# A change to a kernel

A Trainium2 kernel in raw Bass. Each change is traced through the code before it is run; then its result is given, and at the end why.

## The inputs

From the reference program:

~~~python
kernel_name = 'mk_gnn_preln_d2_gnn_r8_6b074a'
~~~

The reference program's inputs, by name, type and shape:

~~~text
x: float32 [1250, 512]
src: int32 [21250]
dst: int32 [21250]
edge_attr_128: float32 [21250, 128]
L0_gnn_Wl0: float32 [512, 512]
L0_gnn_bl0: float32 [512]
L0_gnn_Wr0: float32 [512, 512]
L0_gnn_Wl1: float32 [512, 512]
L0_gnn_bl1: float32 [512]
L0_gnn_Wr1: float32 [512, 512]
L1_gnn_W1: float32 [512, 640]
L1_gnn_b1: float32 [512]
L1_gnn_W2: float32 [512, 512]
L1_gnn_b2: float32 [512]
L1_gnn_W_ih: float32 [1536, 512]
L1_gnn_W_hh: float32 [1536, 512]
L1_gnn_b_ih: float32 [1536]
L1_gnn_b_hh: float32 [1536]
L1_gnn_gamma: float32 [512]
L1_gnn_beta: float32 [512]
L1_gnn_run_mean: float32 [512]
L1_gnn_run_var: float32 [512]
~~~

## The kernel

This version passes the check below. Parts that the changes do not touch are left out, as marked.

~~~python
import concourse.bass as bass
from concourse import mybir
from contextlib import ExitStack
P = 128
N = 1250
D = 512
ED = 128
E = 21250
NT = -(-N // P)
NP = NT * P
LAST = N - (NT - 1) * P
KC = D // P
ET = -(-E // P)
FULL = E // P
TAIL = E - FULL * P
TC = 172
ROWS2 = ET - P
EPS = 1e-5
NG = 14
GT = 12
GP = GT // 2
NPAIR = -(-ET // 2)
NQUAD = -(-NPAIR // 2)
PAIRS_OF = [min(GP, NPAIR - g * GP) for g in range(NG)]
def tiles_of(n):
    return min(2, ET - 2 * n)
def gathers_of(b):
    return sum(16 * tiles_of(n) for n in range(b, NPAIR, GB))
BASE_MAX = NP - P
NW = 10
GA = 3
MA = FULL // GA
NA = MA + 1
AW = 32
NWA = NP // AW
A_MAX = NP - AW
TRIPLE_OF = [range(GA * g, min(GA * (g + 1), FULL)) for g in range(NA)]
RB = 4
GENERAL_AT = 20
U_AT = 64
GB = 5
EB = 4
MB = 3
QB = 3
JOBS = [("Wl0", k) for k in range(KC)]
# ... lines 46 to 49 left out
FIRST_H = KC
PHASE_A = len(JOBS)
# ... lines 52 to 71 left out
JOB = {name: i for i, name in enumerate(JOBS)}
LN_CHUNKS = [(0, NT), (0, NT - 2), (NT - 2, NT)]
STAGED = ["Wl0", "Wr0", "Wl1", "Wr1", "W1a", "W2", "hh_r", "ih_r", "ih_n", "hh_n", "ih_z", "hh_z"]
LAST_JOB = {w: JOB[(w, KC - 1)] for w in STAGED}
LAST_JOB["W1a"] = JOB[("W1b", 0)]
SLOT = {"Wl0": "A", "Wr0": "B", "Wl1": "A", "Wr1": "B", "W1a": "A", "W1b": "E", "W2": "B", "hh_r": "A",
        "ih_r": "C", "ih_n": "B", "hh_n": "A", "ih_z": "C", "hh_z": "B"}
def build_gnn(nc, x, src, dst, edge_attr, Wl0, bl0, Wr0, Wl1, bl1, Wr1, W1, b1, W2, b2, W_ih, W_hh,
              b_ih, b_hh, gamma, beta, run_mean, run_var, out, p_table, h_stash, xh_stash):
    f32, f32r, f16, i32 = mybir.dt.float32, mybir.dt.float32r, mybir.dt.float16, mybir.dt.int32
    ALU, ACT, AX = mybir.AluOpType, mybir.ActivationFunctionType, mybir.AxisListType
# ... lines 83 to 86 left out
    with ExitStack() as ctx:
        KB = 1024
        top = [nc.sbuf_base + (-nc.sbuf_base) % 32]
        def region(nbytes):
            at = top[0]
            top[0] += nbytes
            assert top[0] <= nc.sbuf_usable_end, (top[0], nc.sbuf_usable_end)
            return at
        class Part:
            def __init__(self, start, nbytes):
                self.at, self.end = start, start + nbytes
            def __call__(self, name, shape, dt):
                size = mybir.dt.size(dt)
                for s in shape[1:]:
                    size *= s
                size += (-size) % 32
                t = nc.alloc_sbuf_tensor_at(name, shape, dt, offset=self.at)
                self.at += size
                assert self.at <= self.end, (name, self.at - self.end)
                return t
        def part(nbytes):
            return Part(region(nbytes), nbytes)
        misc = part(13 * KB + KB // 4 + 320)
        ident = misc("ident", [P, P], f32)
        iota = misc("iota", [P, P], f32)
        srcI = misc("srcI", [P, TC], i32)
        dstF = misc("dstF", [P, TC], f32)
        tab = misc("tab", [1, 96], i32)
        ones1 = misc("ones1", [P, 1], f32)
        cnt = misc("cnt", [P, NT], f32)
        rcnt = misc("rcnt", [P, NT], f32)
        bn6 = misc("bn6", [P, NT, 6], f32)
        mv = misc("mv", [P, NT, 2], f32)
        ln = misc("ln", [P, 6, NT], f32)
        rstd = misc("rstd", [P, NT], f32)
        shift = misc("shift", [P, NT], f32)
        w1b_at = misc.at
        W1b_hi = misc("W1b_hi", [P, D], f32r)
        W1b_lo = misc("W1b_lo", [P, D], f32r)
        ring = Part(w1b_at, 4 * KB)
        hot_b = [ring(f"hot_b{j}", [P, P], f16) for j in range(RB)]
        hot_k = [ring(f"hot_k{j}", [P, NT * AW], f16) for j in range(RB)]
        W1b_done = Part(w1b_at, 4 * KB)
        bin_b = W1b_done("bin_b", [P, D], f32)
        bhn_b = W1b_done("bhn_b", [P, D], f32)
        b2col = misc("b2col", [P, KC], f32)
        base_b = misc("base_b", [P, NG], f32)
        dstR = misc("dstR", [P, NG * GT], f32)
        keys = misc("keys", [P, NG * GT], f32)
        window = misc("window", [P, NW], f32)
        tab2 = misc("tab2", [1, 32], i32)
        sums = misc("sums", [P, 3, NT], f32)
        feat = part(40 * KB)
        feat_at = feat.at
        hT_hi = feat("hT_hi", [P, NT, D], f32r)
        hT_lo = feat("hT_lo", [P, NT, D], f32r)
        x1 = Part(feat_at, 20 * KB)("x1", [P, NT, D], f32)
        slots = part(32 * KB)
        slot = {s: (slots(f"slot{s}_hi", [P, KC, D], f32r), slots(f"slot{s}_lo", [P, KC, D], f32r))
                for s in "AB"}
        slot["E"] = (W1b_hi, W1b_lo)
        stage = part(10 * KB)("stage", [P, KC, D + ED], f32)
        asum = [stage[:, j, D:D + ED] for j in range(2)]
        big = region(70 * KB)
        sage = Part(big, 70 * KB)
        at_at = sage.at
        AT = sage("AT", [P, NT, NP], f32)
        AT_r = Part(at_at, 50 * KB)("AT_r", [P, NT, NP], f32r)
        u_at = sage.at
        u_hi = sage("u_hi", [P, NT, D], f32r)
        u_all = Part(u_at, 20 * KB)("u_all", [P, NT, D], f32)
        rows = Part(feat_at, 40 * KB)
        dst_i = rows("dst_i", [P, 2, P], i32)
        src_i = rows("src_i", [P, 2, P], i32)
        real_i = rows("real_i", [P, P], i32)
        dst_f = rows("dst_f", [P, 2, P], f32)
        src_f = rows("src_f", [P, 2, P], f32)
        real_f = rows("real_f", [P, P], f32)
        ends = rows("ends", [P, 4], f32)
        ends_w = rows("ends_w", [P, 4, P], f32)
        gends = rows("gends", [P, 4, NG], f32)
        gline = rows("gline", [P, 4], f32)
        from_b = rows("from_b", [P, NG], f32)
        block_i = rows("block_i", [P, 2, P], i32)
        block_f = rows("block_f", [P, 2, P], f32)
        place_f = rows("place_f", [P, 2, P], f32)
        key_f = rows("key_f", [P, 2, P], f32)
        away = rows("away", [P, 4, TC], f32)
        keyW = rows("keyW", [P, TC], f32)
        reach = rows("reach", [P, 5, NA + 1], f32)
        narrow = rows("narrow", [P, 4], f32)
        line = rows("line", [1, 3, ET], f32)
        ordered = rows("ordered", [1, 4], f32)
        def inside(at, nbytes):
            return Part(big + int(at * KB), int(nbytes * KB))
        before = inside(0, 20)
        h2 = before("h2", [P, NT, D], f32)
        m_hi = [inside(8 * j, 4)(f"m_hi{j}", [P, 2 * D], f32r) for j in range(MB)]
        m_lo = [inside(8 * j + 4, 4)(f"m_lo{j}", [P, 2 * D], f32r) for j in range(MB)]
        Racc = inside(24, 22)("Racc", [P, KC, NP], f32)
        edge = inside(44, 26)
        ea = [edge(f"ea{j}", [P, 2, ED], f32) for j in range(EB)]
        eaT_hi = [edge(f"eaT_hi{j}", [P, 4 * P], f32r) for j in range(2)]
        eaT_lo = [edge(f"eaT_lo{j}", [P, 4 * P], f32r) for j in range(2)]
        hot = [edge(f"hot{j}", [P, 2 * P], f32r) for j in range(MB)]
        apart = edge("apart", [P, 2 * P], f32)
        Rtmp = [edge(f"Rtmp{j}", [P, D], f32) for j in range(2)]
        ones_f = edge("ones_f", [P, P], f32)
        diag = [edge(f"diag{j}", [P, P], f32) for j in range(2)]
        RT_lo = inside(0, 20)("RT_lo", [P, KC, NP], f32r)
        RT_hi = inside(46, 20)("RT_hi", [P, KC, NP], f32r)
        in_ta = inside(20, 4)
        ta = [in_ta(f"ta{j}", [P, D], f32) for j in range(2)]
# ... lines 200 to 202 left out
        tc = [gru("tc0", [P, D], f32), inside(66, 2)("tc1", [P, D], f32)]
        xs = part(20 * KB)
        x_at = xs.at
        xt = xs("xt", [P, NT, D], f32)
        u_lo = Part(x_at, 20 * KB)("u_lo", [P, NT, D], f32r)
        rn = Part(x_at, 20 * KB)("rn", [P, NT, D], f32)
        in_xs = Part(x_at, 20 * KB)
        gathered = [in_xs(f"gathered{j}", [P, 2 * D], f32) for j in range(GB)]
        tmps = part(12 * KB)
        tmp_at = tmps.at
        va = [tmps(f"va{j}", [P, D], f32) for j in range(2)]
# ... lines 214 to 216 left out
        za = [tmps(f"za{j}", [P, D], f32) for j in range(2)]
        keyed = Part(za_at, 4 * KB)
        iota16 = keyed("iota16", [P, NT * AW], f16)
        placeF = keyed("placeF", [P, TC], f32)
# ... lines 221 to 224 left out
        one_k = keyed("one_k", [P, NT * AW], f16)
        cntb = Part(ht_at, 5 * KB)("cntb", [P, NP], f32)
        gates = Part(tmp_at, 12 * KB)
        td = [gates(f"td{j}", [P, D], f32) for j in range(2)]
        te = [gates(f"te{j}", [P, D], f32) for j in range(2)]
        tf = [gates(f"tf{j}", [P, D], f32) for j in range(2)]
        bias = part(10 * KB)
        bias_at = bias.at
        bl0_b = bias("bl0_b", [P, D], f32)
# ... lines 234 to 236 left out
        B_b = bias("B_b", [P, D], f32)
        sage_done = Part(bias_at, 4 * KB)
        br_b = sage_done("br_b", [P, D], f32)
        bz_b = sage_done("bz_b", [P, D], f32)
        ps = ctx.enter_context(nc.psum_tensor("ps", [P, 8 * D], f32))
        bank = [ps[:, b * D:(b + 1) * D] for b in range(8)]
        psT = [bank[6], bank[7]]
        psO = bank[4][:, 0:NT * AW]
        psG = [bank[2][:, 0:NT * AW], bank[3][:, 0:NT * AW]]
        psQ = [ps[:, 2 * j * D:2 * (j + 1) * D] for j in range(QB)]
        psR, psE = bank[6], bank[7]
        names = """idx_zero idx_loaded x_loaded const at_zero ends_made rows_made tables ends_bcast
# ... lines 249 to 251 left out
            h2_made p_done p_made xh_made h_stored xh_stored bias_loaded bias_sqrt
            u_lo u_whole sums_made
            racc_zero passed gate again R_all RT_hi RT_lo diag_made cntb_done cntb_out agg_done agg_f agg_hi agg_lo
            r_done r_sum r_made n_done n_hn n_mul n_bias n_sum n_made z_done z_sum z_gate z_diff z_mul
            z_base z_out dve_chain pool_chain gate_bias n_bias_loaded""".split()
        S = {n: ctx.enter_context(nc.semaphore("s_" + n)) for n in names}
        of_edges = "keys_made ea_T ea_hi ea_lo q_done m_in m_hi m_lo apart_made hot_made summed R_out R_T R_added".split()
        S.update((n, ctx.enter_context(nc.semaphore("s_" + n))) for n in of_edges)
        ea_loaded = [ctx.enter_context(nc.semaphore(f"s_ea_loaded{j}")) for j in range(EB)]
        p_gathered = [ctx.enter_context(nc.semaphore(f"s_p_gathered{j}")) for j in range(GB)]
        x_again = [ctx.enter_context(nc.semaphore(f"s_x_again{j}")) for j in range(2)]
        p_stored = [ctx.enter_context(nc.semaphore(f"s_p_stored{j}")) for j in range(2)]
        edge_range = range(S[of_edges[0]].num, ea_loaded[EB - 1].num + 1)
        h_loaded = [ctx.enter_context(nc.semaphore(f"s_h_loaded{j}")) for j in range(2)]
        xh_loaded = [ctx.enter_context(nc.semaphore(f"s_xh_loaded{j}")) for j in range(2)]
        out_stored = [ctx.enter_context(nc.semaphore(f"s_out_stored{j}")) for j in range(2)]
        block = ctx.enter_context(nc.Block())
        def general_rounds(eng):
            eng.wait_ge(S["tab_ready"], 1)
            return (eng.value_load(tab[0:1, 64:65], min_val=1, max_val=NWA),
                    eng.value_load(tab[0:1, 65:66], min_val=1, max_val=ET))
        def passes(eng):
            eng.wait_ge(S["tab2_ready"], 1)
            return eng.value_load(tab2[0:1, 0:1], min_val=1, max_val=NW)
        @block.sync
        def _(sp):
            sp.wait_ge(S["idx_zero"], 2)
            for t, a in ((dst_i, dst), (src_i, src)):
                sp.dma_start(t[:, 0, :], a[0:P * P].rearrange("(t p) -> t p", p=P)).then_inc(S["idx_loaded"], 16)
                sp.dma_start(t[0:FULL - P, 1, :], a[P * P:FULL * P].rearrange("(t p) -> t p", p=P))\
                  .then_inc(S["idx_loaded"], 16)
            sp.dma_start(dst_i[FULL - P:FULL - P + 1, 1, P - TAIL:P], dst[FULL * P:E].unsqueeze(0))\
              .then_inc(S["idx_loaded"], 16)
            sp.dma_start(src_i[FULL - P:FULL - P + 1, 1, :], src[E - P:E].unsqueeze(0)).then_inc(S["idx_loaded"], 16)
            sp.dma_start(real_i[0:FULL - P, :], dst[P * P:FULL * P].rearrange("(t p) -> t p", p=P))\
              .then_inc(S["idx_loaded"], 16)
            sp.dma_start(real_i[FULL - P:FULL - P + 1, :], dst[E - P:E].unsqueeze(0)).then_inc(S["idx_loaded"], 16)
            def stage_weights(w):
                if STAGED.index(w):
                    sp.wait_ge(S["tr_pe"], LAST_JOB[STAGED[STAGED.index(w) - 1]] + 1)
                rows_of = weight_rows[w]
                sp.dma_start(stage[:, :, 0:rows_of.shape[1]], rows_of.rearrange("(b p) k -> p b k", p=P))\
                  .then_inc(S["staged"], 16)
# ... lines 295 to 348 left out
        def _(pool):
            chain = [0]
            def link(ins):
                chain[0] += 1
                ins.then_inc(S["pool_chain"], 1)
                pool.wait_ge(S["pool_chain"], chain[0])
# ... lines 355 to 364 left out
            pool.memset(ones1[:, :], 1.0).then_inc(S["const"], 1)
            pool.memset(AT[:, :, :], 0.0).then_inc(S["at_zero"], 1)
            pool.iota(iota[:, :], pattern=[[1, P]], base=0, channel_multiplier=0,
                      allow_small_or_imprecise_dtypes=True)
# ... lines 369 to 410 left out
        def _(act):
# ... lines 412 to 416 left out
            def ln_root(k):
                act.wait_ge(S["ln_stats"], k + 1)
                a, b = LN_CHUNKS[k]
                act.activation(ln[:, 1, a:b], ln[:, 0, a:b], ACT.Sqrt).then_inc(S["ln_sqrt"], 1)
            def hi_part(name, k):
                j = JOB[(name, k)]
                act.wait_ge(S["tr_pe"], j + 1)
                if name in ("h", "g", "h2"):
                    o = hT_hi[:, k, :]
                elif name == "W1b":
                    o = W1b_hi[:, :]
                else:
                    o = slot[SLOT[name]][0][:, k, :]
                i = psT[j % 2][:, :]
                act.activation(o, i, ACT.Copy).then_inc(S["tr_hi"], 1)
# ... lines 432 to 445 left out
            def make_h(c):
                if c < 2:
                    act.wait_ge(S["ln_ready"], 1)
                else:
                    act.wait_ge(S["tr_pe"], JOB[("h", c - 2)] + 1)
                act.activation(ht[c % 2][:, :], xt[:, c, :], ACT.Relu, bias=shift[:, c:c + 1],
                               scale=rstd[:, c:c + 1]).then_inc(S["h_made"], 1)
# ... lines 453 to 463 left out
            def u_out(layer, n):
                act.wait_ge(S["u_done"], layer * NT + n + 1)
                act.activation(u_hi[:, n, :], bank[n % 2], ACT.Copy).then_inc(S["u_out"], 1)
            for n in range(NT):
                u_out(0, n)
# ... lines 469 to 482 left out
            def reload_x(n):
                act.dma_start(ht[n % 2][0:P if n < NT - 1 else LAST, :], x[n * P:min((n + 1) * P, N), :])\
                   .then_inc(x_again[n % 2], 16)
# ... lines 486 to 498 left out
            def make_h2(n):
                act.activation(h2[:, n, :], x1[:, n, :], ACT.Relu, bias=shift[:, n:n + 1],
                               scale=rstd[:, n:n + 1]).then_inc(S["h2_made"], 1)
            def store_p(n):
                act.wait_ge(S["p_made"], n + 1)
                act.dma_start(p_table[n * P:(n + 1) * P, :], va[n % 2][:, :]).then_inc(p_stored[n % 2], 16)
            def hi_of_edges(q):
                w = P * min(4, ET - 4 * q)
                act.wait_ge(S["ea_T"], q + 1)
                if q >= 2:
                    act.wait_ge(S["q_done"], 2 * q - 2)
                act.activation(eaT_hi[q % 2][:, 0:w], psE[:, 0:w], ACT.Copy).then_inc(S["ea_hi"], 1)
            def relu_messages(n):
                act.wait_ge(S["m_in"], n + 1)
                if n >= MB:
                    act.wait_ge(S["summed"], n - MB + 1)
                w = D * tiles_of(n)
                act.activation(m_hi[n % MB][:, 0:w], psQ[n % QB][:, 0:w], ACT.Relu).then_inc(S["m_hi"], 1)
            def distances(n):
                if n:
                    act.wait_ge(S["hot_made"], n)
                for j in range(tiles_of(n)):
                    act.activation(apart[:, j * P:(j + 1) * P], iota[:, :], ACT.Abs,
                                   bias=dstR[:, 2 * n + j:2 * n + j + 1], scale=-1.0).then_inc(S["apart_made"], 1)
            def one_hot(n):
                act.wait_ge(S["apart_made"], min(2 * (n + 1), ET))
                w = P * tiles_of(n)
                act.activation(hot[n % MB][:, 0:w], apart[:, 0:w], ACT.Relu, bias=1.0, scale=-1.0)\
                   .then_inc(S["hot_made"], 1)
            def take_window(g):
                act.wait_ge(S["summed"], min(GP * (g + 1), NPAIR))
                if g >= 2:
                    act.wait_ge(S["R_T"], g - 1)
                act.activation(Rtmp[g % 2][:, :], psR, ACT.Copy).then_inc(S["R_out"], 1)
# ... lines 533 to 572 left out
            for i in range(6):
                nb, half = i // 2, i % 2
                w = min(D, NP - nb * D)
                act.activation(RT_hi[:, 2 * half:2 * half + 2, nb * D:nb * D + w],
                               Racc[:, 2 * half:2 * half + 2, nb * D:nb * D + w], ACT.Copy).then_inc(S["RT_hi"], 1)
            for i in range(3 * KC):
                nb, oc = i // KC, i % KC
                act.wait_ge(S["agg_f"], i + 1)
                act.wait_ge(S["agg_done"], KC * (nb + 1))
                w = min(D, NP - nb * D)
                act.activation(RT_hi[:, oc, nb * D:nb * D + w], ta[i % 2][:, 0:w], ACT.Copy).then_inc(S["agg_hi"], 1)
                if i == 3:
# ... lines 585 to 612 left out
        def _(dve):
            chain = [0]
            def link(ins):
                chain[0] += 1
                ins.then_inc(S["dve_chain"], 1)
                dve.wait_ge(S["dve_chain"], chain[0])
            dve.wait_ge(S["idx_loaded"], 16 * 8)
            dve.tensor_copy(real_f[0:ROWS2, :], real_i[0:ROWS2, :])
            link(dve.tensor_copy(dst_f[:, :, :], dst_i[:, :, :]))
            dve.tensor_reduce(ends[:, 0:1], dst_f[:, 0, :], AX.X, ALU.min)
            dve.tensor_reduce(ends[:, 1:2], dst_f[:, 0, :], AX.X, ALU.max)
            dve.tensor_reduce(ends[0:ROWS2, 2:3], real_f[0:ROWS2, :], AX.X, ALU.min)
            link(dve.tensor_reduce(ends[0:ROWS2, 3:4], real_f[0:ROWS2, :], AX.X, ALU.max))
            dve.tensor_copy(ends_w[:, 0:2, :], ends[:, 0:2].unsqueeze(2).to_broadcast([P, 2, P]))
            dve.tensor_copy(ends_w[0:ROWS2, 2:4, :], ends[0:ROWS2, 2:4].unsqueeze(2).to_broadcast([ROWS2, 2, P]))\
# ... lines 628 to 634 left out
            dve.wait_ge(S["ends_bcast"], 1)
            for k, op in ((0, ALU.min), (1, ALU.max)):
                t = psT[1][:, k * 256:k * 256 + ET]
                dve.tensor_reduce(reach[:, k, 0:MA], t[:, 0:GA * MA].rearrange("p (g t) -> p g t", t=GA), AX.X, op)
                link(dve.tensor_copy(reach[:, k, MA:MA + 2], t[:, GA * MA:ET]))
            link(dve.tensor_scalar(reach[:, 2, :], reach[:, 0, :], float(A_MAX), None, ALU.min))
            link(dve.tensor_tensor(reach[:, 3, :], reach[:, 1, :], reach[:, 2, :], ALU.subtract))
            link(dve.tensor_reduce(narrow[:, 0:1], reach[:, 3, :], AX.X, ALU.max))
            link(dve.tensor_scalar(narrow[:, 1:2], narrow[:, 0:1], float(AW - 1), None, ALU.is_le))
            dve.tensor_scalar(narrow[:, 2:3], narrow[:, 1:2], -8192.0, 8191.0, ALU.mult, ALU.add)
            link(dve.tensor_scalar(narrow[:, 3:4], reach[:, 2, NA:NA + 1], narrow[:, 1:2], None, ALU.mult))
            link(dve.tensor_scalar(reach[:, 4, :], reach[:, 2, :], narrow[:, 2:3], None, ALU.add))
            dve.wait_ge(S["tables"], 1)
            dve.wait_ge(S["const"], 2)
            dve.tensor_scalar(placeF[:, :], bank[5][:, 256:256 + TC], 1.0, None, ALU.add)
            dve.tensor_scalar(keyF[:, :], bank[5][:, 0:TC], 1.0, None, ALU.add)
            dve.tensor_scalar(from_w[:, :], from_w[:, :], narrow[:, 3:4], None, ALU.add)
            dve.tensor_tensor(keyA[:, :].rearrange("p (g t) -> p g t", t=GA),
                              bank[5][:, 0:NA * GA].rearrange("p (g t) -> p g t", t=GA),
                              reach[:, 4, 0:NA].unsqueeze(2).to_broadcast([P, NA, GA]), ALU.subtract)
            dve.tensor_copy(tab[0:1, 0:NA], reach[0:1, 2, 0:NA])
            dve.tensor_scalar(tab[0:1, 64:65], narrow[0:1, 1:2], float(1 - NWA), float(NWA), ALU.mult, ALU.add)
            dve.tensor_scalar(tab[0:1, 65:66], narrow[0:1, 1:2], float(1 - ET), float(ET), ALU.mult, ALU.add)
            dve.tensor_scalar(tab[0:1, 66:67], narrow[0:1, 1:2], float(ET - 1), None, ALU.mult)
            dve.tensor_copy(tab[0:1, 67:68], narrow[0:1, 3:4]).then_inc(S["tab_ready"], 1)
            def ln_begin(k):
                a, b = LN_CHUNKS[k]
                dve.tensor_scalar(ln[:, 0, a:b], mv[:, a:b, 1], EPS, None, ALU.add).then_inc(S["ln_stats"], 1)
            def ln_finish(k):
                a, b = LN_CHUNKS[k]
                dve.wait_ge(S["ln_sqrt"], k + 1)
                link(dve.reciprocal(ln[:, 2, a:b], ln[:, 1, a:b]))
                link(dve.tensor_tensor(ln[:, 3, a:b], ln[:, 2, a:b], ln[:, 2, a:b], ALU.mult))
                link(dve.tensor_tensor(ln[:, 4, a:b], ln[:, 3, a:b], ln[:, 0, a:b], ALU.mult))
                link(dve.tensor_scalar(ln[:, 5, a:b], ln[:, 4, a:b], -0.5, 1.5, ALU.mult, ALU.add))
                link(dve.tensor_tensor(rstd[:, a:b], ln[:, 5, a:b], ln[:, 2, a:b], ALU.mult))
                dve.scalar_tensor_tensor(shift[:, a:b], mv[:, a:b, 0], -1.0, rstd[:, a:b], ALU.mult, ALU.mult)\
                   .then_inc(S["ln_ready"], 1)
            def lo_part(name, k):
                j = JOB[(name, k)]
                dve.wait_ge(S["tr_hi"], j + 1)
                if name in ("h", "g", "h2"):
                    hi, lo = (t[:, k, :] for t in (hT_hi, hT_lo))
                elif name == "W1b":
                    hi, lo = W1b_hi[:, :], W1b_lo[:, :]
                else:
                    hi, lo = (t[:, k, :] for t in slot[SLOT[name]])
                i = psT[j % 2][:, :]
                dve.tensor_tensor(lo, i, hi.bitcast(f32), ALU.subtract).then_inc(S["tr_lo"], 1)
            def edge_tables():
                dve.wait_ge(S["tables"], 2)
                dve.wait_ge(S["const"], 3)
                dve.tensor_copy(dstF[:, :], psT[0][:, 0:TC])
                dve.tensor_copy(srcI[:, :], psT[0][:, 256:256 + TC])
                link(dve.tensor_copy(line[0:1, 0, :], psT[1][0:1, 0:ET]))
                dve.tensor_tensor(line[0:1, 1, 0:ET - 1], psT[1][0:1, 256:255 + ET], line[0:1, 0, 1:ET], ALU.subtract)
                link(dve.tensor_tensor(line[0:1, 2, 0:ET - 32], psT[1][0:1, 256:224 + ET], line[0:1, 0, 32:ET],
                                       ALU.subtract))
                dve.tensor_reduce(ordered[0:1, 0:1], line[0:1, 1, 0:ET - 1], AX.X, ALU.max)
                link(dve.tensor_reduce(ordered[0:1, 1:2], line[0:1, 2, 0:ET - 32], AX.X, ALU.max))
                link(dve.tensor_scalar(ordered[0:1, 2:3], ordered[0:1, 0:1], 0.0, None, ALU.is_gt))
                dve.scalar_tensor_tensor(tab[0:1, 80:81], ordered[0:1, 1:2], 0.0, ordered[0:1, 2:3], ALU.is_ge, ALU.max)
                full = (NG - 1) * GT
                for k, op in ((0, ALU.min), (1, ALU.max)):
                    t = psT[1][:, k * 256:k * 256 + ET]
                    dve.tensor_reduce(gends[:, k, 0:NG - 1], t[:, 0:full].rearrange("p (g t) -> p g t", t=GT), AX.X, op)
                    link(dve.tensor_reduce(gends[:, k, NG - 1:NG], t[:, full:ET], AX.X, op))
                link(dve.tensor_scalar(base_b[:, :], gends[:, 0, :], float(BASE_MAX), None, ALU.min))
                link(dve.tensor_tensor(gends[:, 2, :], gends[:, 1, :], base_b[:, :], ALU.subtract))
                link(dve.tensor_reduce(gline[:, 0:1], gends[:, 2, :], AX.X, ALU.max))
                link(dve.tensor_scalar(gline[:, 1:2], gline[:, 0:1], float(P - 1), None, ALU.is_le))
                dve.tensor_scalar(tab2[0:1, 0:1], gline[0:1, 1:2], float(1 - NW), float(NW), ALU.mult, ALU.add)
                link(dve.tensor_scalar(from_b[:, :], base_b[:, :], gline[:, 1:2], None, ALU.mult))
                dve.tensor_copy(tab2[0:1, 2:2 + NG], from_b[0:1, :])
                dve.tensor_tensor(keys[:, :].rearrange("p (g t) -> p g t", t=GT),
                                  dstF[:, 0:NG * GT].rearrange("p (g t) -> p g t", t=GT),
                                  from_b[:, :].unsqueeze(2).to_broadcast([P, NG, GT]), ALU.subtract)\
                   .then_inc(S["tab2_ready"], 1)
            def tile_hots(t):
                if t >= RB:
                    dve.wait_ge(S["hot_used"], t - RB + 1)
                dve.tensor_scalar(hot_b[t % RB][:, :], iota16[:, 0:P], placeF[:, t:t + 1], None, ALU.is_equal)
                dve.tensor_scalar(hot_k[t % RB][:, :], iota16[:, :], keyA[:, t:t + 1], None, ALU.is_equal)\
                   .then_inc(S["hot_ready"], 1)
            def add_counts(g):
                base = dve.value_load(tab[0:1, g:g + 1], min_val=0, max_val=A_MAX)
                dve.wait_ge(S["hot_used"], TRIPLE_OF[g][-1] + 1)
                if g:
                    dve.wait_ge(S["a_added"], g)
                else:
                    dve.wait_ge(S["at_zero"], 1)
                if GA * g + GA + 1 > GENERAL_AT:
                    dve.wait_ge(S["one_all"], 1)
                o = AT[:, :, bass.ds(base, AW)]
                dve.tensor_tensor(o, psG[g % 2].rearrange("p (s d) -> p s d", s=NT), o, ALU.add)\
                   .then_inc(S["a_added"], 1)
            def column_sums(n):
                dve.tensor_reduce(asum[n % 2], AT[:, :, n * P:(n + 1) * P].rearrange("p s d -> p d s"), AX.X, ALU.add)\
                   .then_inc(S["asum_made"], 1)
            def counts_of(n):
                dve.wait_ge(S["cnt_done"], n + 1)
                dve.tensor_copy(cnt[:, n:n + 1], bank[n % 2][:, 0:1])
                link(dve.tensor_scalar(rcnt[:, n:n + 1], bank[n % 2][:, 0:1], 1.0, None, ALU.max))
                dve.reciprocal(rcnt[:, n:n + 1], rcnt[:, n:n + 1]).then_inc(S["cnt_out"], 1)
                dve.wait_ge(S["cnt_out"], n + 1)
            def u_lo_of(layer, n):
                dve.wait_ge(S["u_out"], layer * NT + n + 1)
                dve.tensor_tensor(u_lo[:, n, :], bank[n % 2], u_hi[:, n, :].bitcast(f32), ALU.subtract)\
                   .then_inc(S["u_lo"], 1)
            def general_way():
                dve.wait_ge(S["a_added"], (GENERAL_AT - 1) // GA)
                windows_a, tiles_a = general_rounds(dve)
                off = dve.value_load(tab[0:1, 66:67], min_val=0, max_val=ET - 1)
                base_a = dve.value_load(tab[0:1, 67:68], min_val=0, max_val=A_MAX)
                with dve.Fori(0, windows_a) as w:
                    start = from_w[:, bass.ds(w, 1)]
                    dve.tensor_scalar(away[:, 0, :], dstF[:, :], start, None, ALU.subtract)
                    dve.tensor_scalar(away[:, 1, :], keyF[:, :], start, None, ALU.subtract).then_inc(S["one_step"], 1)
                    dve.wait_ge(S["one_step"], w * 4 + 1)
                    dve.tensor_scalar(away[:, 2, :], away[:, 0, :], 0.0, None, ALU.is_ge).then_inc(S["one_step"], 1)
# ... lines 755 to 759 left out
                    with dve.Fori(0, tiles_a) as t:
                        tile = nc.s_assert_within(dve.snap(t + off), 0, ET - 1,
                                                  skip_runtime_bounds_check_because="one of the two is zero")
                        at = nc.s_assert_within(dve.snap(w * AW + base_a), 0, A_MAX,
# ... lines 764 to 766 left out
                        dve.tensor_scalar(one_k[:, :], iota16[:, :], keyW[:, bass.ds(tile, 1)], None, ALU.is_equal)\
                           .then_inc(S["one_ready"], 1)
                        dve.wait_ge(S["one_used"], w * ET + t + 1)
                        dve.wait_ge(S["one_added"], w * ET + t + 1)
                        o = AT[:, :, bass.ds(at, AW)]
                        dve.tensor_tensor(o, psO.rearrange("p (s d) -> p s d", s=NT), o, ALU.add)\
                           .then_inc(S["one_added"], 1)
                dve.drain().then_inc(S["one_all"], 1)
            dve.wait_ge(S["tab_ready"], 1)
            for t in range(FULL):
                tile_hots(t)
                if t >= GA + 1 and t % GA == 1:
# ... lines 779 to 796 left out
                if t >= U_AT + 11 and (t - U_AT - 11) % NT == 0:
                    u_lo_of(0, (t - U_AT - 11) // NT)
            for g in range((FULL - GA - 2) // GA + 1, NA):
                add_counts(g)
            dve.wait_ge(S["a_added"], NA)
            column_sums(0)
            column_sums(1)
            def u_whole(layer):
                dve.wait_ge(S["u_lo"], (layer + 1) * NT)
                with dve.If(exact > 0):
                    for n in range(NT):
                        dve.tensor_tensor(u_all[:, n, :], u_hi[:, n, :].bitcast(f32), u_lo[:, n, :].bitcast(f32),
                                          ALU.add)
                dve.drain().then_inc(S["u_whole"], 1)
# ... lines 811 to 813 left out
            def sage_sum(layer, n):
                dve.wait_ge(S["sv_done"], layer * NT + n + 1)
                if layer == 0 and n >= 2:
                    dve.wait_ge(S["g_made"], n - 1)
                link(dve.tensor_tensor(va[n % 2][:, :], bank[4 + n % 2], (bl0_b, bl1_b)[layer][:, :], ALU.add))
                dve.scalar_tensor_tensor(za[n % 2][:, :], bank[2 + n % 2], rcnt[:, n:n + 1], va[n % 2][:, :],
                                         ALU.mult, ALU.add).then_inc(S["z_made"], 1)
# ... lines 821 to 835 left out
            def stats(n):
                dve.wait_ge(S["x1_made"], n + 1)
                link(dve.bn_stats(bn6[:, n, :], x1[:, n, :]))
                return dve.bn_aggr(mv[:, n, :], bn6[:, n, :])
            for n in range(NT):
                sage_sum(1, n)
                dve.wait_ge(S["z_made"], NT + n + 1)
                dve.wait_ge(x_again[n % 2], 16 * (n // 2 + 1))
                dve.scalar_tensor_tensor(x1[:, n, :], za[n % 2][:, :], 0.0, ht[n % 2][:, :], ALU.max, ALU.add)\
                   .then_inc(S["x1_made"], 1)
                if n < NT - 1:
                    last = stats(n)
                if n < KC:
                    lo_part("W1a", n)
                if n == KC:
                    lo_part("W1b", 0)
                if n == NT - 3:
                    link(last)
                    ln_begin(1)
                    ln_finish(1)
            def lo_of_edges(q):
                w = P * min(4, ET - 4 * q)
                dve.wait_ge(S["ea_hi"], q + 1)
                if q >= 2:
                    dve.wait_ge(S["q_done"], 2 * q - 2)
                dve.tensor_tensor(eaT_lo[q % 2][:, 0:w], psE[:, 0:w], eaT_hi[q % 2][:, 0:w].bitcast(f32),
                                  ALU.subtract).then_inc(S["ea_lo"], 1)
            def add_gathered(n, w):
                dve.wait_ge(S["q_done"], n + 1)
                dve.wait_ge(p_gathered[n % GB], w * gathers_of(n % GB) + 32 * (n // GB) + 16 * tiles_of(n))
                k = D * tiles_of(n)
                dve.tensor_tensor(psQ[n % QB][:, 0:k], psQ[n % QB][:, 0:k], gathered[n % GB][:, 0:k], ALU.add)\
                   .then_inc(S["m_in"], 1)
            def lo_of_messages(n):
                dve.wait_ge(S["m_hi"], n + 1)
                if n >= MB:
                    dve.wait_ge(S["summed"], n - MB + 1)
                w = D * tiles_of(n)
                dve.scalar_tensor_tensor(m_lo[n % MB][:, 0:w], psQ[n % QB][:, 0:w], 0.0,
                                         m_hi[n % MB][:, 0:w].bitcast(f32),
                                         ALU.max, ALU.subtract).then_inc(S["m_lo"], 1)
            def add_window(g, w):
                base = dve.value_load(tab2[0:1, 2 + g:3 + g], min_val=0, max_val=BASE_MAX)
                base = nc.s_assert_within(dve.snap(base + w * P), 0, BASE_MAX,
                                          skip_runtime_bounds_check_because="either is zero")
                dve.wait_ge(S["R_T"], g + 1)
                if g:
                    dve.wait_ge(S["R_added"], g)
                o = Racc[:, :, bass.ds(base, P)]
                dve.tensor_tensor(o, psE.rearrange("p (k n) -> p k n", k=KC), o, ALU.add)\
                   .then_inc(S["R_added" if g < NG - 1 else "R_all"], 1)
            def diagonal(c):
                if c >= 2:
                    dve.wait_ge(S["cntb_done"], c - 1)
                dve.tensor_scalar(diag[c % 2][:, :], ident[:, :], cnt[:, c:c + 1], None, ALU.mult)\
                   .then_inc(S["diag_made"], 1)
            def cntb_copy(q):
                w = min(D, NP - q * D)
                dve.wait_ge(S["cntb_done"], min(NT, KC * (q + 1)))
                dve.tensor_copy(cntb[:, q * D:q * D + w], bank[(3, 4, 2)[q]][:, 0:w]).then_inc(S["cntb_out"], 1)
# ... lines 896 to 952 left out
            def agg_lo(i):
                nb, oc = i // KC, i % KC
                w = min(D, NP - nb * D)
                dve.wait_ge(S["agg_hi"], i + 1)
                dve.tensor_tensor(RT_lo[:, oc, nb * D:nb * D + w], ta[i % 2][:, 0:w],
                                  RT_hi[:, oc, nb * D:nb * D + w].bitcast(f32), ALU.subtract)\
                   .then_inc(S["agg_lo"], 1)
            for i in range(3 * KC):
                nb, oc = i // KC, i % KC
                w = min(D, NP - nb * D)
                dve.wait_ge(S["agg_done"], i + 1)
                if i >= 2:
# ... lines 965 to 1001 left out
            def n_sum(n):
                dve.wait_ge(S["n_bias"], n + 1)
                if n >= 2:
                    dve.wait_ge(S["n_made"], n - 1)
                dve.tensor_tensor(te[n % 2][:, :], bank[2 + n % 2], ta[n % 2][:, :], ALU.add).then_inc(S["n_sum"], 1)
# ... lines 1007 to 1042 left out
        def _(pe):
# ... lines 1044 to 1046 left out
            for q, (lo, hi) in enumerate(((0, 2), (1, 3))):
                pe.matmul(psT[1][:, q * 256:q * 256 + P], ends_w[:, lo, :], ident[:, :], start=True, stop=True)
                last = pe.matmul(psT[1][:, q * 256 + P:q * 256 + ET], ends_w[0:ROWS2, hi, :],
                                 ident[0:ROWS2, 0:ROWS2], start=True, stop=True)
            last.then_inc(S["ends_bcast"], 1)
            pe.wait_ge(S["rows_made"], 1)
            for o, one, two_of in ((bank[5], key_f, place_f), (psT[0], dst_f, src_f)):
                for q, rows_f in enumerate((one, two_of)):
                    pe.transpose(o[:, q * 256:q * 256 + P], rows_f[:, 0, :], ident[:, :])
                    last = pe.transpose(o[:, q * 256 + P:q * 256 + TC], rows_f[0:two, 1, :], ident[0:two, 0:two])
                last.then_inc(S["tables"], 1)
            def job(name, k):
                j = JOB[(name, k)]
# ... lines 1060 to 1063 left out
                for b in range(KC):
# ... lines 1065 to 1070 left out
                    else:
                        i = stage[:, b, k * P:(k + 1) * P]
                    last = pe.transpose(psT[j % 2][:, b * P:(b + 1) * P], i, ident[:, :])
                last.then_inc(S["tr_pe"], 1)
            def product(o, lhs, rhs, start=True, stop=True):
                for kc in range(KC):
                    for p, (a, b) in enumerate(((0, 0), (0, 1), (1, 0))):
                        last = pe.matmul(o, lhs[a](kc), rhs[b](kc), start=start and kc == 0 and p == 0,
                                         stop=stop and kc == KC - 1 and p == 2)
                return last
            def nodes(t, n):
                if t is RT:
                    return tuple((lambda kc, y=y: y[:, kc, n * P:(n + 1) * P]) for y in t)
                return tuple((lambda kc, y=y: y[:, n, kc * P:(kc + 1) * P]) for y in t)
            def weights(name):
                return tuple((lambda kc, y=y: y[:, kc, :]) for y in slot[SLOT[name]])
            hT, RT = (hT_hi, hT_lo), (RT_hi, RT_lo)
            def count_tile(t):
                g = t // GA
                if t % GA == 0 and g >= 2:
                    pe.wait_ge(S["a_added"], g - 1)
                pe.wait_ge(S["hot_ready"], t + 1)
                pe.matmul(psG[g % 2], hot_b[t % RB][:, :], hot_k[t % RB][:, :], start=t == TRIPLE_OF[g][0],
                          stop=t == TRIPLE_OF[g][-1]).then_inc(S["hot_used"], 1)
            def general_way():
                windows_a, tiles_a = general_rounds(pe)
                pe.sem_inc(S["one_added"], 1)
                with pe.Fori(0, windows_a) as w:
                    with pe.Fori(0, tiles_a) as t:
                        pe.wait_ge(S["one_ready"], w * ET + t + 1)
                        pe.matmul(psO, one_b[:, :], one_k[:, :], start=True, stop=True).then_inc(S["one_used"], 1)
            def step_u(n, kc):
                if kc == 0:
                    if n >= 2:
                        pe.wait_ge(S["u_lo"], n - 1)
                    pe.wait_ge(S["tr_lo"], JOB[("h", n)] + 1)
                for p, (a, b) in enumerate(((0, 0), (0, 1), (1, 0))):
                    last = pe.matmul(bank[n % 2], nodes(hT, n)[a](kc), weights("Wl0")[b](kc),
                                     start=kc == 0 and p == 0, stop=kc == KC - 1 and p == 2)
                if kc == KC - 1:
                    last.then_inc(S["u_done"], 1)
            pe.wait_ge(S["const"], 2)
            for t in range(FULL):
                count_tile(t)
                if t == GENERAL_AT:
                    general_way()
                if t in (22, 23):
                    job("Wl0", t - 22)
                if t in (30, 31):
                    job("Wl0", t - 28)
                if 35 <= t < 35 + 2 * (PHASE_A - FIRST_H) and t % 2:
                    name, k = JOBS[FIRST_H + (t - 35) // 2]
                    if name == "h":
                        pe.wait_ge(S["h_made"], k + 1)
                    job(name, k)
                if t >= U_AT and (t - U_AT) % NT in (0, 2, 5, 7) and (t - U_AT) // NT < NT:
                    step_u((t - U_AT) // NT, (0, 2, 5, 7).index((t - U_AT) % NT))
            def product_u(layer, n):
                i = layer * NT + n
                pe.wait_ge(S["u_lo"], i - 1)
                pe.wait_ge(S["tr_lo"], JOB[("g", n)] + 1)
                product(bank[n % 2], nodes(hT, n), weights(f"Wl{layer}")).then_inc(S["u_done"], 1)
            def product_sv(layer, n):
                i = layer * NT + n
                if n == 0:
                    pe.wait_ge(S["tr_lo"], LAST_JOB[f"Wr{layer}"] + 1)
                if i >= 2:
                    pe.wait_ge(S["z_made"], i - 1)
                product(bank[4 + n % 2], nodes(hT, n), weights(f"Wr{layer}"))
                if n == 0:
                    pe.wait_ge(S["u_whole"], layer + 1)
                if layer == 0:
                    pe.wait_ge(S["asum_made"], n + 1)
                    if n >= 2:
                        pe.wait_ge(S["cnt_out"], n - 1)
                    pe.matmul(bank[n % 2][:, 0:1], asum[n % 2], ones1[:, :], start=True, stop=True)\
                      .then_inc(S["cnt_done"], 1)
                o = bank[2 + n % 2]
                with pe.If(exact > 0):
                    for s in range(NT):
                        last = pe.matmul(o, AT[:, s, n * P:(n + 1) * P], u_all[:, s, :],
                                         start=s == 0, stop=s == NT - 1)
                    last.then_inc(S["sv_done"], 1)
                with pe.Else():
                    for s in range(NT):
                        pe.matmul(o, AT_r[:, s, n * P:(n + 1) * P], u_hi[:, s, :], start=s == 0, stop=False)
                        last = pe.matmul(o, AT_r[:, s, n * P:(n + 1) * P], u_lo[:, s, :],
                                         start=False, stop=s == NT - 1)
                    last.then_inc(S["sv_done"], 1)
            exact = pe.value_load(tab[0:1, 80:81], min_val=0, max_val=1)
            for n in range(NT):
                if n < KC:
                    job("Wl1", n)
                product_sv(0, n)
                if n:
                    pe.wait_ge(S["g_made"], n)
                    job("g", n - 1)
            for n in range(NT):
                product_u(1, n)
                if n == 0:
                    pe.wait_ge(S["g_made"], NT)
                    job("g", NT - 1)
                if n < KC:
                    job("Wr1", n)
            for n in range(NT):
                if n < KC:
                    job("W1a", n)
                if n == KC:
                    job("W1b", 0)
                product_sv(1, n)
            def transpose_edges(q):
                pairs = range(2 * q, min(2 * q + 2, NPAIR))
                for n in pairs:
                    pe.wait_ge(ea_loaded[n % EB], 16 * (n // EB + 1))
                if q >= 1:
                    pe.wait_ge(S["ea_lo"], q)
                turned = (2 * q - 3 - 3) // GP
                if turned > 0:
                    pe.wait_ge(S["R_added"], turned)
                for n in pairs:
                    for j in range(tiles_of(n)):
                        k = 2 * (n % 2) + j
                        last = pe.transpose(psE[:, k * P:(k + 1) * P], ea[n % EB][:, j, :], ident[:, :])
                last.then_inc(S["ea_T"], 1)
            def multiply_edges(n):
                q = n // 2
                hi, lo = (t[q % 2][:, n % 2 * 2 * P:(n % 2 + 1) * 2 * P] for t in (eaT_hi, eaT_lo))
                pe.wait_ge(S["ea_lo"], q + 1)
                if n >= QB:
                    pe.wait_ge(S["m_lo"], n - QB + 1)
                for j in range(tiles_of(n)):
                    o, e = psQ[n % QB][:, j * D:(j + 1) * D], slice(j * P, (j + 1) * P)
                    pe.matmul(o, hi[:, e], W1b_hi[:, :], start=True, stop=False)
                    pe.matmul(o, hi[:, e], W1b_lo[:, :], start=False, stop=False)
                    last = pe.matmul(o, lo[:, e], W1b_hi[:, :], start=False, stop=True)
                last.then_inc(S["q_done"], 1)
            def sum_messages(n):
                g, i = n // GP, n % GP
                pe.wait_ge(S["m_lo"], n + 1)
                pe.wait_ge(S["hot_made"], n + 1)
                if i == 0 and g:
                    pe.wait_ge(S["R_out"], g)
                for j in range(tiles_of(n)):
                    h = hot[n % MB][:, j * P:(j + 1) * P]
                    pe.matmul(psR, h, m_hi[n % MB][:, j * D:(j + 1) * D], start=i == 0 and j == 0, stop=False)
                    last = pe.matmul(psR, h, m_lo[n % MB][:, j * D:(j + 1) * D],
                                     start=False, stop=i == PAIRS_OF[g] - 1 and j == tiles_of(n) - 1)
                last.then_inc(S["summed"], 1)
            def turn_window(g):
                pe.wait_ge(S["R_out"], g + 1)
                pe.wait_ge(S["ea_lo"], min((GP * (g + 1) + 6) // 2, NQUAD))
                for b in range(KC):
                    last = pe.transpose(psE[:, b * P:(b + 1) * P], Rtmp[g % 2][:, b * P:(b + 1) * P], ident[:, :])
                last.then_inc(S["R_T"], 1)
            def job_h2(n):
                pe.wait_ge(S["h2_made"], n + 1)
                job("h2", n)
# ... lines 1228 to 1243 left out
            def state_part(n, kc):
                for p, (a, b) in enumerate(((0, 0), (0, 1), (1, 0))):
                    pe.matmul(bank[n % 2], nodes(hT, n)[a](kc), weights("hh_r")[b](kc),
                              start=kc == 0 and p == 0, stop=False)
            pe.wait_ge(S["p_made"], NT)
            pe.wait_ge(S["cntb_out"], 3)
# ... lines 1250 to 1274 left out
            for i in range(3 * KC):
                nb, oc = i // KC, i % KC
                w = min(D, NP - nb * D)
                if i >= 4:
                    pe.wait_ge(S["agg_f"], i - 3)
                for kc in range(KC):
                    if oc == 0 and kc % 2 == 0:
                        pe.wait_ge(S["RT_lo"], 2 * nb + kc // 2 + 1)
                    for p, (a, b) in enumerate(((0, 0), (0, 1), (1, 0))):
                        last = pe.matmul(bank[2 + i % 4][:, 0:w], w2[a][:, kc, oc * P:(oc + 1) * P],
                                         RT[b][:, kc, nb * D:nb * D + w], start=kc == 0 and p == 0,
                                         stop=kc == KC - 1 and p == 2)
                last.then_inc(S["agg_done"], 1)
                if 4 <= i < 4 + KC:
                    job("ih_r", i - 4)
            def r_state(n):
                if n >= 2:
                    pe.wait_ge(S["r_sum"], n - 1)
                product(bank[n % 2], nodes(hT, n), weights("hh_r"), stop=False)
            pe.wait_ge(S["tr_lo"], LAST_JOB["ih_r"] + 1)
            pe.wait_ge(S["agg_f"], 3 * KC)
            pe.wait_ge(S["agg_lo"], 3 * KC)
            for n in range(NT):
                if n >= 2:
                    r_state(n)
                product(bank[n % 2], nodes(RT, n), weights("ih_r"), start=False).then_inc(S["r_done"], 1)
                if n < KC:
                    job("ih_n", n)
            def n_input(n):
                if n >= 2:
                    pe.wait_ge(S["n_sum"], n - 1)
                product(bank[2 + n % 2], nodes(RT, n), weights("ih_n"))
# ... lines 1307 to 1317 left out
            def z_input(n):
                if n >= 2:
                    pe.wait_ge(S["z_sum"], n - 1)
                product(bank[n % 2], nodes(RT, n), weights("ih_z"), stop=False)
            pe.wait_ge(S["r_sum"], NT)
            for n in range(2):
# ... lines 1324 to 1327 left out
            for n in range(NT):
                if n >= 2:
                    z_input(n)
                product(bank[n % 2], nodes(hT, n), weights("hh_z"), start=False).then_inc(S["z_done"], 1)
_INS = ['x', 'src', 'dst', 'edge_attr_128', 'L0_gnn_Wl0', 'L0_gnn_bl0', 'L0_gnn_Wr0', 'L0_gnn_Wl1', 'L0_gnn_bl1',
        'L0_gnn_Wr1', 'L1_gnn_W1', 'L1_gnn_b1', 'L1_gnn_W2', 'L1_gnn_b2', 'L1_gnn_W_ih', 'L1_gnn_W_hh',
        'L1_gnn_b_ih', 'L1_gnn_b_hh', 'L1_gnn_gamma', 'L1_gnn_beta', 'L1_gnn_run_mean', 'L1_gnn_run_var']
def kernel(**inputs):
# ... lines 1336 to 1338 left out
    from concourse.bass_utils import run_bass_kernel_spmd as _run
    nc = _bacc.Bacc("TRN2", target_bir_lowering=False, num_devices=1)
    arrays, args = {}, []
    for name in _INS:
        a = _np.ascontiguousarray(inputs[name])
        arrays[f"in_{name}"] = a
        args.append(nc.dram_tensor(f"in_{name}", a.shape, _mybir.dt.from_np(a.dtype), kind="ExternalInput").ap())
    f32 = _mybir.dt.float32
    args.append(nc.dram_tensor("out_0", (N, D), f32, kind="ExternalOutput").ap())
    args.append(nc.dram_tensor("p_table", (NP, D), f32, kind="Internal").ap())
    args.append(nc.dram_tensor("h_stash", (P, NT, D), f32, kind="Internal").ap())
    args.append(nc.dram_tensor("xh_stash", (P, NT, D), f32, kind="Internal").ap())
# ... lines 1351 to 1354 left out
~~~

## The check

Each version is built for the chip and then run in the instruction-level simulator with its race detector on. The run must end, and the outputs must be finite and agree with the reference within bounds. A version can fail by a data race, a semaphore race, a deadlock, NaN or inf, wrong values, a read of memory that it has not written, or a refusal by the build. The simulator fills memory that was never written with NaN and refuses most reads of bytes that still belong to an earlier tile.

## Change 1, to the kernel above

~~~diff
--- before.py
+++ after.py
@@ -151,7 +151,6 @@
         sage = Part(big, 70 * KB)
         at_at = sage.at
         AT = sage("AT", [P, NT, NP], f32)
-        AT_r = Part(at_at, 50 * KB)("AT_r", [P, NT, NP], f32r)
         u_at = sage.at
         u_hi = sage("u_hi", [P, NT, D], f32r)
         u_all = Part(u_at, 20 * KB)("u_all", [P, NT, D], f32)
@@ -687,11 +686,12 @@
                 dve.tensor_copy(dstF[:, :], psT[0][:, 0:TC])
                 dve.tensor_copy(srcI[:, :], psT[0][:, 256:256 + TC])
                 link(dve.tensor_copy(line[0:1, 0, :], psT[1][0:1, 0:ET]))
-                dve.tensor_tensor(line[0:1, 1, 0:ET - 1], psT[1][0:1, 256:255 + ET], line[0:1, 0, 1:ET], ALU.subtract)
-                link(dve.tensor_tensor(line[0:1, 2, 0:ET - 32], psT[1][0:1, 256:224 + ET], line[0:1, 0, 32:ET],
+                dve.tensor_tensor(line[0:1, 1, 0:FULL - 1], psT[1][0:1, 256:255 + FULL], line[0:1, 0, 1:FULL],
+                                  ALU.subtract)
+                link(dve.tensor_tensor(line[0:1, 2, 0:FULL - 31], psT[1][0:1, 256:225 + FULL], line[0:1, 0, 31:FULL],
                                        ALU.subtract))
-                dve.tensor_reduce(ordered[0:1, 0:1], line[0:1, 1, 0:ET - 1], AX.X, ALU.max)
-                link(dve.tensor_reduce(ordered[0:1, 1:2], line[0:1, 2, 0:ET - 32], AX.X, ALU.max))
+                dve.tensor_reduce(ordered[0:1, 0:1], line[0:1, 1, 0:FULL - 1], AX.X, ALU.max)
+                link(dve.tensor_reduce(ordered[0:1, 1:2], line[0:1, 2, 0:FULL - 31], AX.X, ALU.max))
                 link(dve.tensor_scalar(ordered[0:1, 2:3], ordered[0:1, 0:1], 0.0, None, ALU.is_gt))
                 dve.scalar_tensor_tensor(tab[0:1, 80:81], ordered[0:1, 1:2], 0.0, ordered[0:1, 2:3], ALU.is_ge, ALU.max)
                 full = (NG - 1) * GT
@@ -1153,8 +1153,8 @@
                     last.then_inc(S["sv_done"], 1)
                 with pe.Else():
                     for s in range(NT):
-                        pe.matmul(o, AT_r[:, s, n * P:(n + 1) * P], u_hi[:, s, :], start=s == 0, stop=False)
-                        last = pe.matmul(o, AT_r[:, s, n * P:(n + 1) * P], u_lo[:, s, :],
+                        pe.matmul(o, AT[:, s, n * P:(n + 1) * P].bitcast(f32r), u_hi[:, s, :], start=s == 0, stop=False)
+                        last = pe.matmul(o, AT[:, s, n * P:(n + 1) * P].bitcast(f32r), u_lo[:, s, :],
                                          start=False, stop=s == NT - 1)
                     last.then_inc(S["sv_done"], 1)
             exact = pe.value_load(tab[0:1, 80:81], min_val=0, max_val=1)
~~~

### Trace

1. The diff, in order.
 - Hunk 1 removes the alias `AT_r` (f32r, 50 KB at `at_at`). `AT` keeps its bytes, and `u_at` follows `AT` as before.
 - Hunk 2 (`edge_tables`, VectorE) changes the first comparison from ET-1 = 166 to FULL-1 = 165 elements. The second changes from distance 32 over 135 elements to distance 31 over FULL-31 = 135 elements. The reduces follow. It touches `line`, `ordered`, `psT[1]` (bank 7) and `tab[0:1, 80:81]`.
 - Hunk 3 (`product_sv`, TensorE) makes the Else branch read `AT[...]` with `.bitcast(f32r)` as stationary operand in place of `AT_r`.

2. Space. `AT` is 10 * 1280 * 4 = 51200 bytes, exactly 50 KB, so `AT_r` covered the same bytes. `AT_r` came from its own `Part`, so removing it moves no other offset. `at_at` is merely unused.

3. Indices of the first comparison. `psT[1][0:1, 256:255 + FULL]` is 256:421, which is 165 elements. `line[0:1, 0, 1:FULL]` is 1:166, also 165, and the output 0:165 matches.

4. Indices of the second. 256:225+166 = 391 gives 135, `line[0:1, 0, 31:FULL]` gives 135, and the output 0:135 gives 135. The reduces read exactly 0:165 and 0:135, all written. One PSUM input and one SBUF input each is legal for VectorE.

5. Ordering in hunk 2. `link` before the first subtraction fences row 0 of `line`. The linked second subtraction carries a `dve_chain` increment, and the chain wait comes before both reduces. Is the unlinked first subtraction covered? The instruction after it on the same strict FIFO queue is the linked one, as in the old code, and the lengths hardly change. The linked second reduce likewise stands before `ordered[0:1, 2:3]` is formed. No wait was removed.

6. What the test means. The last row of `real_i` is `dst[E - P:E]`, and with TAIL = 21250 - 166*128 = 2 it repeats 126 edges of tile 165. The old comparison at t = 165 took max[165] - min[166], where min[166] covers those repeats. It is above 0 even for sorted `dst`, unless those edges are nearly constant. So the old `exact` was 1 in nearly every case. Now t stops at 164, comparing against tile 165, and sorted `dst` can give `exact` = 0. The Else branch can become live.

7. Is the Else branch numerically safe? A node present in tiles t and t+31 makes max[t] - min[t+31] >= 0 and sets `exact`. Without that, sorted tiles let a node span at most 31 tiles, 31*128 = 3968 edges, plus the 2 unchecked tail edges: 3970. The old distance allowed 32*128 = 4096. The new bound is smaller, so an integer that fitted f32r under the old limit still fits. An unsorted tail of two edges only adds to counts in `AT` and does not break the limit. `u_hi` plus `u_lo` carries the value, so no wrong sum is seen.

8. Ordering of the Else branch. VectorE's `u_whole(layer)` waits `u_lo` >= 10 or 20, and its `drain` increment stands outside the If, so it fires either way. TensorE waits `u_whole` >= layer+1 at n = 0, before any read. `AT` is complete by `dve.wait_ge(S["a_added"], NA)`, NA = 56, and `column_sums` follows on the same engine, with TensorE waiting on `asum_made`. Both branches increment `sv_done` once, so n = 0, 5 and 9 give 1, 6 and 10 in layer 0.

9. Reuse in layer 1. `u_out(1, 0)` waits `u_done` >= 11, raised by `product_u(1, 0)`, which TensorE issues after all ten layer-0 `product_sv` calls. The Trainium skill's TensorE page says matmuls complete in program order, so the old `u_hi` and `u_lo` reads are finished. `u_lo_of` then waits `u_out`. No race opens when the Else branch runs.

10. The new operand. Who writes `AT`, and with what dtype? `pool.memset(AT[:, :, :], 0.0)`, and in `add_counts` and `general_way` a `tensor_tensor` into `AT[:, :, bass.ds(...)]`, all through an f32 tensor. Every other f32r operand visible at a matmul is a tensor declared f32r and written as such, among them `hT_hi`, `u_hi`, `u_lo`, `eaT_hi`, `hot`, `m_hi`, `W1b_hi`. All visible bitcasts run the other way, `hi.bitcast(f32)`, for VectorE reads. The one f32-written matrix consumed as f32r went through a separately named alias that has no writer of its own.

11. Does that matter at the build? A builder that tracks producers by tensor would find no producer for `AT_r`, but would now find f32 producers for the same operand `AT`. A check that f32r matmul inputs were rounded to f32r by their producers would then refuse. The Else branch is built whatever `exact` becomes at run time. The Trainium skill does not say that such a check exists. Size and alignment raise nothing: 4 bytes to 4 bytes, unit step, 128 columns. The evidence is the code's own pattern, an alias kept where `.bitcast` was at hand.

12. Left-out lines might name `AT_r`; `job` and `z_finish` are partly unseen, and nothing printed suggests such a use.

13. Weighing. Indices, waits, limits and values all close, and the newly live branch is ordered by `u_whole` and `asum_made`. The only open risk is the f32-written `AT` read as f32r under its own name, which would be met first, at build, on every schedule. The forecast leans narrowly to a refusal there, with a pass nearly as likely.

Verdict before the run: the build refuses it (chance of passing: 45 in 100).

### Result

The version passed the check.

## Why change 1 passed

A near version read memory that it had not written, or went out of bounds:

~~~text
RuntimeError: Attempt to read data for sbuf tensor AT_r_90 (id: 47) accessed memory that's potentially conflicting with
  - AT_89 (line 103, 
~~~

From that version to this one:

~~~diff
--- before.py
+++ after.py
@@ -152,5 +152,4 @@
         at_at = sage.at
         AT = sage("AT", [P, NT, NP], f32)
-        AT_r = Part(at_at, 50 * KB)("AT_r", [P, NT, NP], f32r)
         u_at = sage.at
         u_hi = sage("u_hi", [P, NT, D], f32r)
@@ -1155,6 +1154,6 @@
                 with pe.Else():
                     for s in range(NT):
-                        pe.matmul(o, AT_r[:, s, n * P:(n + 1) * P], u_hi[:, s, :], start=s == 0, stop=False)
-                        last = pe.matmul(o, AT_r[:, s, n * P:(n + 1) * P], u_lo[:, s, :],
+                        pe.matmul(o, AT[:, s, n * P:(n + 1) * P].bitcast(f32r), u_hi[:, s, :], start=s == 0, stop=False)
+                        last = pe.matmul(o, AT[:, s, n * P:(n + 1) * P].bitcast(f32r), u_lo[:, s, :],
                                          start=False, stop=s == NT - 1)
                     last.then_inc(S["sv_done"], 1)
~~~

The change makes the Else branch of `product_sv` likely to run. The old test also compared tile 165's maximum with tile 166's minimum, and tile 166's row in `real_i` is `dst[E - P:E]`, which repeats 126 edges of tile 165. Sorted `dst` therefore nearly always gave `exact` = 1. With `FULL` as the limit, sorted input can give 0.

The near version had the same new test but still read the counts through `AT_r`, a second tensor over the bytes of `AT`. Its message says so: a read for `AT_r_90` touched memory "potentially conflicting with" `AT_89`. Every printed write of those bytes before the Else branch's reads goes through `AT`: `pool.memset(AT[:, :, :], 0.0)` and the `tensor_tensor` into `AT[:, :, bass.ds(base, AW)]` in `add_counts` and into `AT[:, :, bass.ds(at, AW)]` in `general_way`. Nothing printed writes `AT_r`.

The deciding rule comes from the check's text and the message: the simulator refuses most reads of bytes that belong to another tensor, and the read of this matmul operand is one of them. In this version `AT[:, s, n * P:(n + 1) * P].bitcast(f32r)` names the tensor that was written, so the owner matches. Order is kept by `dve.wait_ge(S["a_added"], NA)` and then TensorE's waits on `u_whole` and `asum_made`. The pass also shows that this build accepts the bitcast. Among the printed lines only the Else branch reads `AT_r`, so the near version's message shows that this branch ran there, with `exact` = 0. The old kernel most likely passed because the Else branch was built but never executed; no printed run shows the value of `exact` in the old kernel.

On a chip. No chip run of this version is shown, and a pass in the simulator leaves that open.

The trace in hindsight. Step 11 went wrong. It supposed a builder check that would "find no producer for `AT_r`" and refuse f32 producers of `AT`, with no page, message or printed line behind it. The build accepted the operand.

Step 10 had the real point in hand, an alias "that has no writer of its own", and step 6 had found that the Else branch can become live. Together with the stated refusal to read bytes of another tensor, they show that `AT_r` would have failed once the branch ran, and that the bitcast cures it. The steps were never joined.

Step 7 leans on an unstated f32r integer limit; its span counts, 3970 against the old 4096, hold whether or not the unchecked tail is sorted, since a tail of two edges adds at most 2. Step 13 left out that the bitcast cures the alias read that the near version failed on. Steps 3, 4 and 8 recount correctly: 165, 135, and `sv_done` at 1, 6 and 10.

To carry over. When a change can make a formerly untaken branch run, check for each operand there that its bytes were written under the same tensor name; a `.bitcast` of the written tensor keeps that name, an overlaid alias does not.
